# A change to a kernel

A Trainium2 kernel in raw Bass. Each change is traced through the code before it is run; then its result is given, and at the end why.

## The inputs

From the reference program:

~~~python
kernel_name = 'mk_sandwich_d2_jaxref_r8_a6d8a6'
~~~

The reference program's inputs, by name, type and shape:

~~~text
L0_attn_x: float32 [2, 512, 512]
L0_attn_wq: float32 [512, 512]
L0_attn_wk: float32 [512, 512]
L0_attn_wv: float32 [512, 512]
L0_attn_wo: float32 [512, 512]
L0_ffn_gate_w: float32 [1376, 512]
L0_ffn_up_w: float32 [1376, 512]
L0_ffn_down_w: float32 [512, 1376]
L0_ffn_gate_a: float32 [16, 512]
L0_ffn_gate_b: float32 [1376, 16]
L0_ffn_up_a: float32 [16, 512]
L0_ffn_up_b: float32 [1376, 16]
L0_ffn_down_a: float32 [16, 1376]
L0_ffn_down_b: float32 [512, 16]
L1_attn_Win: float32 [64, 512]
L1_attn_bin: float32 [64]
L1_attn_ln1_w: float32 [4, 64]
L1_attn_ln1_b: float32 [4, 64]
L1_attn_phz_re: float32 [4, 64]
L1_attn_phz_im: float32 [4, 64]
L1_attn_lc_re: float32 [4, 64]
L1_attn_lc_im: float32 [4, 64]
L1_attn_sc_lin: float32 [4, 64]
L1_attn_ln2_w: float32 [4, 64]
L1_attn_ln2_b: float32 [4, 64]
L1_attn_W1: float32 [4, 256, 64]
L1_attn_b1: float32 [4, 256]
L1_attn_W2: float32 [4, 64, 256]
L1_attn_b2: float32 [4, 64]
L1_attn_lnl_w: float32 [64]
L1_attn_lnl_b: float32 [64]
L1_attn_Wout: float32 [512, 64]
L1_attn_bout: float32 [512]
L1_ffn_w1: int32 [5504, 64]
L1_ffn_s1: float32 [11008]
L1_ffn_w2: int32 [5504, 64]
L1_ffn_s2: float32 [11008]
L1_ffn_w3: int32 [5504, 64]
L1_ffn_s3: float32 [11008]
~~~

## The kernel

This version passes the check below. Parts that the changes do not touch are left out, as marked.

~~~python
from collections import defaultdict
from contextlib import ExitStack
import concourse.bass as bass
from concourse import mybir
F32 = mybir.dt.float32
F32R = mybir.dt.float32r
BF16 = mybir.dt.bfloat16
I32 = mybir.dt.int32
ALU = mybir.AluOpType
ACT = mybir.ActivationFunctionType
AX_X = mybir.AxisListType.X
P = 128
B, S, D = 2, 512, 512
N = B * S
NT = N // P
TB = S // P
KD = D // P
H, HD = 32, 16
NPAIR = H // 2
F = 1376
HT = [(k * P, min(P, F - k * P)) for k in range((F + P - 1) // P)]
GROUPS = [(0, 4), (4, 8), (8, 11)]
RING = 5
STAGED = 6
CHUNKS = ((0, 4, 1, 5), (2, 6, 3, 7))
ORD = CHUNKS[0] + CHUNKS[1]
PROBS = 6
RANK = 16
GROUP4 = 64
C = 64
DEPTH, DFF = 4, 256
EPS = 1e-5
HALF = S // 2
TURN_LOW, TURN_HIGH = 32, 16
def sandwich(nc, a, out):
    es = ExitStack()
    sems = {}
    def sem(name):
        if name not in sems:
            sems[name] = es.enter_context(nc.semaphore(name))
        return sems[name]
    def sb(ctx, name, shape, dt=F32):
        return ctx.enter_context(nc.sbuf_tensor(name, shape, dt))
    with es:
# ... lines 45 to 48 left out
        xt_hi = sb(es, "xt_hi", [P, KD, N], F32R)
        xt_lo = sb(es, "xt_lo", [P, KD, N], F32R)
# ... lines 51 to 57 left out
        neghalf = sb(es, "neghalf", [P, 4])
        bnst = sb(es, "bnst", [P, 6])
        mv = sb(es, "mv", [P, 8, NT, 2])
        ve = sb(es, "ve", [P, 8, NT])
        rstd = sb(es, "rstd", [P, 8, NT])
        xn = sb(es, "xn", [P, 2, D])
        shifts = sb(es, "shifts", [P, 5, 2], I32)
        low_rows = sb(es, "low_rows", [P, 3])
# ... lines 66 to 69 left out
            w_hi = sb(at, "w_hi", [P, 3, KD, D], F32R)
            w_lo = sb(at, "w_lo", [P, 3, KD, D], F32R)
# ... lines 72 to 89 left out
                o_lo = sb(sub, "o_lo", [P, 2, KD, P], F32R)
        ff = ExitStack()
        with ff:
# ... lines 93 to 97 left out
            carry = sb(ff, "carry", [P, 4, DEPTH])
            negmean, shift_x, off = (sb(ff, name, [P, NT]) for name in ("negmean", "shift_x", "off"))
            off_tmp = sb(ff, "off_tmp", [P, 3, NT])
# ... lines 101 to 106 left out
            lora_x = sb(ff, "lora_x", [P, 2, D], F32R)
            lora_x_hi = sb(ff, "lora_x_hi", [P, D], F32R)
            turns = sb(ff, "turns", [P, DEPTH, 2, HALF])
            wd_hi = sb(ff, "wd_hi", [P, RING, D], F32R)
            wd_lo = sb(ff, "wd_lo", [P, RING, D], F32R)
            h_hi = sb(ff, "h_hi", [P, RING, D], F32R)
# ... lines 113 to 116 left out
            h_lo = sb(ff, "h_lo", [P, RING, D], F32R)
# ... lines 118 to 123 left out
            with ExitStack() as mx:
                g1 = sb(mx, "g1", [P, 2, B, HALF])
                ht, hb, hn, active, cos_in, sin_in, cos_out, sin_out = (
                    sb(mx, name, [P, HALF]) for name in ("ht", "hb", "hn", "active", "cos_in", "sin_in", "cos_out", "sin_out"))
                dscl = sb(mx, "dscl", [P, DEPTH, P])
# ... lines 129 to 136 stand in the diff
                b1 = sb(mx, "b1", [P, DEPTH, 2])
                last = sb(mx, "last", [P, 2])
                mbn = sb(mx, "mbn", [P, 4, 6])
# ... lines 140 to 149 stand in the diff
        ONE, TWO, TURN, FLIP, PV, PLACE, STACK, ALSO = range(8)
        FIRST_WO = [tau for tau in range(NT) if ORD[tau] < TB]
        THEN_WO = [tau for tau in range(NT) if ORD[tau] >= TB]
# ... lines 153 to 158 left out
        for m in range(-1, NQ + 1):
# ... lines 160 to 162 left out
            todo = [(TURN, int(m < 0), 0), (TURN, int(m < 0), 1), (STACK, stack, 0), (TWO, now_a, 0), (ONE, next_a, 3), (PLACE, now_b, 0),
# ... lines 164 to 170 left out
            if m == NQ - 1:
                todo = [(TWO, now_a, 0), (PLACE, now_b, 0), (TWO, now_a, 1), *first_wo(0, 0), (PV, m - 1, 3), (TWO, now_b, 0), *first_wo(0, 1),
# ... lines 173 to 181 left out
        RINGED = [e for e in PERIODS if e[0] in (ONE, TWO, FLIP)]
        nth = {}
        for what in (ONE, TWO, FLIP):
# ... lines 185 to 195 left out
        COMBOS = ((0, 0), (0, 1), (1, 0))
# ... lines 197 to 235 left out
        NM = len(HT)
        STEPS = [(s, ch, m) for s in (1, 3) for ch in range(2) for m in range(NM)]
        PRODUCTS = [(s, ch, m, g) for s, ch, m in STEPS for g in range(2)]
        TILES = [(s, ch, m, c) for s, ch, m in STEPS for c in range(3)]
# ... lines 240 to 252 left out
        plan, todo = {}, {}
        def put(engine, us, *event, after=(), rank=1, lag=0.15):
            plan[event] = (engine, us, after, rank, lag)
        def xn_free(s, tau):
# ... lines 257 to 262 stand in the diff
            if s == 2:
                return []
            if tau % TB >= 2:
                return [("xt_mix", 1, tau - 1)]
# ... lines 267 to 283 stand in the diff
            else:
# ... lines 285 to 314 stand in the diff
                    put("DVE", 0.3, "affine", ch, n + 1, k, after=(("h_turn", ch, n + 1, k),), rank=0)
# ... lines 316 to 329 stand in the diff
        def wout_bank_free(tau):
            return {1: [("gate", tau // TB, 2 * DEPTH - 1, 1, 1)], 3: [("xt_lo", 2, tau - 3)]}.get(tau % TB, [])
        last_main = [None]
        def main(us, *event, after=()):
            put("PE", us, *event, after=[*after, last_main[0]], rank=2, lag=0.0)
            last_main[0] = event
# ... lines 336 to 338 left out
        def weights(s, ch, m):
            n = STEPS.index((s, ch, m))
            for c in range(3):
                w = TILES.index((s, ch, m, c))
                free = [("w_lo",) + TILES[w - STAGED]] + [("d_keep", TILES[w - STAGED][2])] * (TILES[w - STAGED][3] == 2) if w >= STAGED else []
                put("SP", 0.6, "w_in", s, ch, m, c, after=free + ([("q_keep", m, c)] if s == 3 else []), lag=6.0 if s == 1 else 9.0)
                ready = ("w_in", s, ch, m, c)
                if c == 2 and s == 1 and ch == 0:
# ... lines 347 to 349 left out
                    ready = ("merge", m)
                if c < 2:
                    free = [("gate_up",) + STEPS[n - 2] + (c, 2)] if n >= 2 else []
# ... lines 353 to 372 stand in the diff
            for n, (j, m) in enumerate(order):
                tau = TB * ch + j
                start = []
                if (j, m) == next(e for e in order if e[0] == j):
                    before = ("part", s, tau - 2) if gq == 0 else ("sum", s, tau - 2) if gq == 1 else ("y_full", s, tau - 2)
                    if j < 2:
                        before = (EVICT[(gq - 1) % 3], s if gq or ch else 1, (TB * ch if gq else TB * ch - TB) + j + 2)
                        if gq == 0 and ch == 0 and s == 3:
                            before = ("y_full", 1, TB + j + 2)
# ... lines 382 to 390 left out
        def wo_product(n):
            tau = THEN_WO[n]
# ... lines 393 to 399 stand in the diff
            for m in range(NM):
                weights(s, ch, m)
# ... lines 402 to 407 left out
            for j in range(TB):
                boundary(s, TB * ch + j, ("y_full", s, TB * ch + j))
        for i in range(3):
# ... lines 411 to 423 stand in the diff
                wo_product(n - 1)
        wo_product(len(THEN_WO) - 1)
        for tau in range(NT):
            boundary(0, tau, ("y_wo", tau))
        for i in range(3):
# ... lines 429 to 437 stand in the diff
                put("DVE", 1.4, which, k, after=((which, k - 1), ("p_abs",) if which == "p_low" else ("p_low", 4)), rank=3)
        for l in range(DEPTH):
            for k in range(2):
# ... lines 441 to 458 stand in the diff
        FLOW, ends = [], {}
        idle = dict.fromkeys(("PE", "ACT", "DVE", "POOL", "SP"), 0.0)
        users = defaultdict(list)
        missing = {}
        for nth_put, (e, (engine, us, deps, rank, lag)) in enumerate(plan.items()):
            deps = {d for d in deps if d in plan}
            missing[e] = len(deps)
# ... lines 466 to 474 stand in the diff
            idle[engine] = begin + us
            ends[e] = begin + us
# ... lines 477 to 489 left out
        def after(engine, e, *producer):
            assert order_of[producer] < order_of[e], (e, producer)
            engine.wait_ge(sem(producer[0]), counted[producer])
# ... lines 493 to 499 left out
        def wout_bank(tau):
            return bank[(5, 6, 7, 5)[tau % TB]]
# ... lines 502 to 509 left out
        def by_batch(tile, k):
            return tile[:, steps_of(k)].rearrange("p (b c) -> p b c", b=B)
# ... lines 512 to 521 left out
        def _(sp):
# ... lines 523 to 541 left out
                    sp.dma_start(RAW[2], a["wo"].rearrange("(k p) n -> p k n", p=P)).then_inc(sem("wo_in"), 16)
# ... lines 543 to 545 left out
            def flow_step(e):
# ... lines 547 to 575 left out
                elif what == "q_in":
# ... lines 577 to 585 left out
                    else:
                        rows = slice(HT[m][0], HT[m][0] + n)
# ... lines 588 to 597 left out
                    else:
                        dst, src = full2[m, 0:n], src[0:n]
                    sp.dma_start(dst, src).then_inc(sem(f"quant_out{q % 2}"), 16)
# ... lines 601 to 607 stand in the diff
                elif what == "out":
                    t = ORD[i[0]]
                    after(sp, e, "x_sum", 3, i[0])
# ... lines 611 to 621 left out
        def _(pool):
            pool_steps = [0]
            def link(ins):
                pool_steps[0] += 1
                ins.then_inc(sem("pool_step"), 1)
                pool.wait_ge(sem("pool_step"), pool_steps[0])
# ... lines 628 to 664 left out
            def flow_step(e):
# ... lines 666 to 676 left out
                elif what == "w_lo":
# ... lines 678 to 685 left out
                    nc.gpsimd.tensor_tensor(lo, src, hi.bitcast(F32), ALU.subtract).then_inc(sem("w_lo"), 1)
                elif what == "h_lo":
                    s, ch, m = i
                    n, r = hid(m), STEPS.index((s, ch, m))
# ... lines 690 to 701 stand in the diff
                    steps = steps_of(i[2])
                    nc.gpsimd.tensor_tensor(sin_in[:, steps], active[:, steps], turns[:, i[1] // 2, 1, steps], ALU.mult).then_inc(sem("sin_in"), 1)
                elif what == "cos_out":
                    after(pool, e, "cos_scan", *i)
                    steps = steps_of(i[2])
                    nc.gpsimd.tensor_tensor(cos_in[:, steps], cos_out[:, steps], turns[:, i[1] // 2, 0, steps], ALU.mult).then_inc(sem("cos_out"), 1)
                elif what == "h_bias":
                    ch, n, k = i
                    after(pool, e, "h_conv", ch, n - 1, k)
                    nc.gpsimd.tensor_tensor(by_batch(hb, k), by_batch(ht, k), b2b[:, n // 2, :].unsqueeze(1).to_broadcast([P, B, C]), ALU.add).then_inc(sem("h_bias"), 1)
# ... lines 712 to 726 left out
        def _(act):
# ... lines 728 to 760 left out
            def flow_step(e):
# ... lines 762 to 770 left out
                elif what == "y_wo":
                    tau = i[0]
                    after(act, e, "wo", tau)
                    nc.scalar.activation(y[:, ORD[tau], :], wo_bank(tau), ACT.Copy).then_inc(sem("y_wo"), 1)
                elif what == "xn":
# ... lines 776 to 778 left out
                    if s == 0:
                        after(act, e, "wo", FIRST_WO[-1])
                    if s or tau >= 2:
# ... lines 782 to 787 stand in the diff
                    nc.scalar.activation(xt_hi[:, :, tau * P:(tau + 1) * P], xt_bank(s, tau).rearrange("p (k n) -> p k n", k=KD),
                                         ACT.Copy).then_inc(sem("xt_hi"), 1)
                elif what == "xt_mix":
# ... lines 791 to 794 left out
                    nc.scalar.activation(xt_mix[:, tau % 2, :, :], xt_bank(s, tau).rearrange("p (k n) -> p k n", k=KD),
                                         ACT.Copy).then_inc(sem("xt_mix"), 1)
# ... lines 797 to 802 left out
                    nc.scalar.activation(lora_x_hi[:, :], bank[5][:, :], ACT.Copy).then_inc(sem("lora_xh"), 1)
                elif what == "decay":
                    after(act, e, "p_abs")
                    nc.scalar.activation(pw[:, 3, :], pw[:, 2, :], ACT.Tanh).then_inc(sem("decay"), 1)
# ... lines 807 to 817 left out
                                             ACT.Copy).then_inc(sem("w_hi"), 1)
# ... lines 819 to 823 left out
                        nc.scalar.activation(wd_hi[0:n, r % RING, :], src[0:n], ACT.Copy).then_inc(sem("w_hi"), 1)
# ... lines 825 to 830 left out
                    nc.scalar.activation(sg[0:n, r % 2, :], bank[2 * r % 3][0:n, :], ACT.Silu).then_inc(sem("silu"), 1)
# ... lines 832 to 837 left out
                    nc.scalar.activation(h_hi[0:n, r % RING, :], hf[0:n, r % 2, :], ACT.Copy).then_inc(sem("h_hi"), 1)
# ... lines 839 to 841 left out
                    nc.scalar.activation(y[:, ORD[tau], :], bank[3 + tau % 2][:, :], ACT.Copy).then_inc(sem("part"), 1)
# ... lines 843 to 846 left out
                                         scale=chan[:, 0, n // 2:n // 2 + 1]).then_inc(sem("active"), 1)
# ... lines 848 to 851 left out
                                         bias=b1[:, n // 2, f:f + 1]).then_inc(sem("gate"), 1)
# ... lines 853 to 884 left out
        def _(dve):
            dve_steps = [0]
            def link(ins):
                dve_steps[0] += 1
                ins.then_inc(sem("dve_step"), 1)
                dve.wait_ge(sem("dve_step"), dve_steps[0])
# ... lines 891 to 931 left out
            def flow_step(e):
# ... lines 933 to 937 left out
                                            o_tile(tau, 0).bitcast(F32), ALU.subtract).then_inc(sem("o_lo"), 1)
# ... lines 939 to 960 left out
                elif what == "x_sum":
# ... lines 962 to 965 left out
                    if s < 3:
                        nc.vector.scalar_tensor_tensor(out=x[:, t, :], in0=src, scalar=rstd[:, n, tau:tau + 1], in1=x[:, t, :],
                                                       op0=ALU.mult, op1=ALU.add).then_inc(sem("x_sum"), 1)
                    else:
                        after(dve, e, "offsets", tau // TB)
                        link(nc.vector.scalar_tensor_tensor(out=off[:, tau:tau + 1], in0=mv[:, n, tau, 0:1], scalar=rstd[:, n, tau:tau + 1],
# ... lines 972 to 986 stand in the diff
                    nc.vector.tensor_tensor(xt_lo[:, :, tau * P:(tau + 1) * P], xt_bank(s, tau).rearrange("p (k n) -> p k n", k=KD),
                                            xt_hi[:, :, tau * P:(tau + 1) * P].bitcast(F32), ALU.subtract).then_inc(sem("xt_lo"), 1)
# ... lines 989 to 1000 left out
                    ins.then_inc(sem("side_lo"), 1)
                elif what == "lora_x":
# ... lines 1003 to 1006 left out
                    for g in range(2):
                        rows = slice(64 * g, 64 * g + 64)
                        ins = nc.vector.scalar_tensor_tensor(out=lora_x[rows, g, :], in0=lora_x_hi[rows, :].bitcast(F32), scalar=low_rows[rows, 1:2],
                                                             in1=bank[5][rows, :], op0=ALU.mult, op1=ALU.add)
                    ins.then_inc(sem("lora_x"), 1)
# ... lines 1012 to 1016 left out
                    nc.vector.tensor_tensor(raw[0:n, w % STAGED, :], raw[0:n, w % STAGED, :], bank[5][0:n, :], ALU.add).then_inc(sem("merge"), 1)
# ... lines 1018 to 1024 left out
                    nc.vector.tensor_tensor(hf[0:n, r % 2, :], sg[0:n, r % 2, :], bank[(2 * r + 1) % 3][0:n, :], ALU.mult).then_inc(sem("full"), 1)
# ... lines 1026 to 1034 left out
                                            ALU.add).then_inc(sem("sum" if what == "sum" else "y_full"), 1)
# ... lines 1036 to 1047 left out
                    ins.then_inc(sem("q_shift"), 1)
# ... lines 1049 to 1057 left out
                    nc.vector.tensor_tensor(w, w.bitcast(I32), scale, ALU.mult).then_inc(sem("q_scale"), 1)
                elif what == "p_sq":
                    dve.wait_ge(sem("chan_in"), 16)
# ... lines 1061 to 1065 left out
                    nc.vector.tensor_tensor(pw[:, 0, :], pw[:, 5, :], pw[:, 7, :], ALU.add).then_inc(sem("p_sq"), 1)
# ... lines 1067 to 1071 left out
                    nc.vector.tensor_tensor(pw[:, 2, :], pw[:, 5, :], pw[:, 1, :], ALU.mult).then_inc(sem("p_abs"), 1)
                    dve.wait_ge(sem("p_abs"), 1)
# ... lines 1074 to 1081 left out
                elif what == "turns":
# ... lines 1083 to 1092 left out
                    ins.then_inc(sem("turns"), 1)
                    dve.wait_ge(sem("turns"), counted[e])
                elif what == "scales":
                    dve.wait_ge(sem("chan_in"), 16)
                    after(dve, e, "side_lo", 2)
# ... lines 1098 to 1103 stand in the diff
                    dve.wait_ge(sem("mixer_in"), 160)
                    after(dve, e, "win", TB * ch + 2 * k + 1)
                    nc.vector.tensor_tensor(by_batch(ht, k), by_batch(bank[6], k), binb[:, :].unsqueeze(1).to_broadcast([P, B, C]),
                                            ALU.add).then_inc(sem("h_zero"), 1)
                elif what == "h_stats":
                    ch, n, k = i
                    after(dve, e, *(("h_zero", ch, k) if n == 0 else ("h_conv" if n % 2 else "h_mlp", ch, n - 1, k)))
                    for j in range(B * k, B * k + B):
                        ins = nc.vector.bn_stats(mbn[:, j, :], ht[:, j * C:(j + 1) * C])
                    link(ins)
# ... lines 1114 to 1130 stand in the diff
                    nc.vector.tensor_tensor(cos_in[:, steps], active[:, steps], turns[:, i[1] // 2, 0, steps], ALU.mult).then_inc(sem("cos_in"), 1)
                elif what in ("cos_scan", "sin_scan"):
# ... lines 1133 to 1147 left out
                                            ALU.mult).then_inc(sem("sin_out"), 1)
# ... lines 1149 to 1168 left out
                    nc.vector.tensor_scalar(active[:, steps_of(k)], turn_cols(k), w, bias, ALU.mult, ALU.add).then_inc(sem("affine"), 1)
# ... lines 1170 to 1216 left out
        def _(pe):
# ... lines 1218 to 1280 left out
            def flow_step(e):
# ... lines 1282 to 1300 left out
                    ins.then_inc(sem("o_turn"), 1)
# ... lines 1302 to 1311 left out
                                  lambda i, k: W[i][:, 0, k, :], range(KD)).then_inc(sem("wo"), 1)
# ... lines 1313 to 1319 left out
                    ins.then_inc(sem("xt"), 1)
                elif what == "win":
# ... lines 1322 to 1324 left out
                        pe.wait_ge(sem("mixer_in"), 160)
# ... lines 1326 to 1332 left out
                    ins.then_inc(sem("win"), 1)
                elif what == "lora_xa":
# ... lines 1335 to 1341 stand in the diff
                                  lambda i, k: XT[i][:, k, ch * 512:ch * 512 + 512], range(KD)).then_inc(sem("lora_xa"), 1)
                elif what == "merged":
                    m, n = i[0], hid(i[0])
# ... lines 1345 to 1349 left out
                    nc.tensor.matmul(bank[5][0:n, :], side_d[:, HT[m][0]:HT[m][0] + n], side_d[:, F:F + D], start=True, stop=True).then_inc(sem("merged"), 1)
                elif what == "gate_up":
                    s, ch, m, g, part = i
                    n, r = hid(m), STEPS.index((s, ch, m))
                    q = 2 * r + g
# ... lines 1355 to 1361 stand in the diff
                            after(pe, e, "y_wo", THEN_WO[-1])
                    if s == 1 and m == 0 and g == 0 and part == 2:
# ... lines 1364 to 1371 left out
                    ins.then_inc(sem("gate_up"), 1)
# ... lines 1373 to 1391 left out
                    ins.then_inc(sem("down"), 1)
# ... lines 1393 to 1395 left out
                    nc.tensor.transpose(turn_cols(k), hn[:, steps_of(k)], ident[:, :]).then_inc(sem("h_turn"), 1)
# ... lines 1397 to 1403 left out
                    nc.tensor.matmul(back_cols(k), sin_in[:, steps_of(k)], dscl[:, n // 2, :], start=False, stop=True).then_inc(sem("h_back"), 1)
                elif what == "up":
# ... lines 1406 to 1409 left out
                    for f in range(2):
                        for b in range(B):
                            rows = slice(C * b, C * b + C)
                            ins = nc.tensor.matmul(bank[5 + k + b][:, up_cols(k, f)], w1t[rows, n // 2, f * P:(f + 1) * P],
                                                   active[rows, steps_of(k)], start=True, stop=True)
                    ins.then_inc(sem("up"), 1)
                elif what == "h_down":
# ... lines 1417 to 1422 left out
                    ins.then_inc(sem("h_down"), 1)
                elif what == "wout":
                    tau = i[0]
# ... lines 1426 to 1435 stand in the diff
                    flow_step(g)
                elif what == TURN:
                    pe.wait_ge(sem("block_split"), 1 if g == 1 else halves)
# ... lines 1439 to 1487 left out
def kernel(**inputs):
# ... lines 1489 to 1493 left out
    A = {k: np.asarray(w) for k, w in inputs.items()}
    f32 = np.float32
    arr = {}
# ... lines 1497 to 1499 left out
        arr[n] = A["L0_attn_" + n][perm]
# ... lines 1501 to 1505 left out
        arr[name] = np.concatenate([halves, halves], 0).astype(ml_dtypes.bfloat16)
# ... lines 1507 to 1511 left out
    scale = 1.0 / np.sqrt(f32(HD))
    arr["rope_c"] = np.stack([c2 * scale, c2], 1).astype(f32)
    arr["rope_s"] = np.stack([s2 * scale, s2], 1).astype(f32)
    row = np.arange(P)
# ... lines 1516 to 1532 left out
    side = np.zeros((P, F + D), f32)
# ... lines 1534 to 1541 left out
        return np.concatenate([w, w], axis=1).reshape(rows, cols)
    arr["w13"] = np.stack([tiles(bytes_of(A["L1_ffn_" + n], F, D)) for n in ("w1", "w3")], 1)
    arr["w2"] = bytes_of(A["L1_ffn_w2"], D, F).T[:, perm]
    scales = []
# ... lines 1546 to 1555 left out
    arr["shifts"] = sh
    arr["win_t"] = A["L1_attn_Win"][:, perm].T.reshape(KD, P, C).transpose(1, 0, 2)
    w1 = A["L1_attn_W1"].transpose(2, 0, 1)
# ... lines 1559 to 1567 stand in the diff
    ch = np.stack([A["L1_attn_" + n].T for n in names], 1)
    arr["chan"] = np.concatenate([ch, ch], 0)
    arr["b1"] = A["L1_attn_b1"].reshape(DEPTH, 2, P).transpose(2, 0, 1)
# ... lines 1571 to 1584 left out
~~~

## The check

Each version is built for the chip and then run in the instruction-level simulator with its race detector on. The run must end, and the outputs must be finite and agree with the reference within bounds. A version can fail by a data race, a semaphore race, a deadlock, NaN or inf, wrong values, a read of memory that it has not written, or a refusal by the build. The simulator fills memory that was never written with NaN and refuses most reads of bytes that still belong to an earlier tile.

## Change 1, to the kernel above

~~~diff
--- before.py
+++ after.py
@@ -129,8 +129,8 @@
                 w1t = sb(mx, "w1t", [P, DEPTH, DFF])
                 w2t = sb(mx, "w2t", [P, DEPTH, 2, C])
                 wout = sb(mx, "wout", [P, D])
-                bout = sb(mx, "bout", [P, D])
-                first_row = sb(mx, "first_row", [P, P])
+                bout = sb(mx, "bout", [P, D], F32R)
+                one_rows = sb(mx, "one_rows", [P, P], F32R)
                 win = sb(mx, "win", [P, KD, C])
                 binb = sb(mx, "binb", [P, C])
                 b2b = sb(mx, "b2b", [P, DEPTH, C])
@@ -140,10 +140,16 @@
                 mmv = sb(mx, "mmv", [P, 4, 2])
                 var_eps = sb(mx, "var_eps", [P, 4])
                 inv_dev = sb(mx, "inv_dev", [P, 4])
+                less_mean = sb(mx, "less_mean", [P, 4])
+                shift_h = sb(mx, "shift_h", [P, 4])
             with ExitStack() as mx:
                 xt_mix = sb(mx, "xt_mix", [P, 2, KD, P])
+            with ExitStack() as bias:
+                sb(bias, "before_bias", [P, 1792])
+                bout_raw = sb(bias, "bout_raw", [P, D])
+                one_raw = sb(bias, "one_raw", [P, P])
             with ExitStack() as stage:
-                sb(stage, "before_stage", [P, 6912])
+                sb(stage, "before_stage", [P, 6920])
                 stage_w = sb(stage, "stage_w", [P, 2, D])
                 stage_s = sb(stage, "stage_s", [P, 2, D])
         block = es.enter_context(nc.Block())
@@ -257,6 +263,8 @@
             if tau % TB >= 2 or s == 0:
                 return ("xt", s, tau - 2)
             return ("xt", *((0, NT - 1), (2, TB - 1), (1, TB - 1), (1, NT - 1))[2 * s - 2 + tau // TB])
+        def turned_tiles(s, ch):
+            return [("xt_lo", s, TB * ch + j) for j in range(TB)]
         def xt_bank_free(s, tau):
             if s == 0:
                 return [("xt_lo", 0, tau - 2)] if tau >= 2 else []
@@ -267,17 +275,17 @@
             return [("xt_lo", 2, j) for j in range(TB)] if tau >= TB else [("xt_lo", 0, NT - 2), ("merge", NM - 1), ("lora_x", 1)] if tau == 0 else [("xt_lo", 0, NT - 1)]
         def boundary(s, tau, ready):
             ch, rank = tau // TB, int(s < 2)
-            put("DVE", 0.9, "y_stats", s, tau, after=(ready,), rank=rank)
-            put("POOL", 1.0, "y_rstd", s, tau, after=(("y_stats", s, tau),), rank=0)
-            put("DVE", 0.75 if s < 3 else 1.5, "x_sum", s, tau, after=(("y_rstd", s, tau),), rank=rank)
+            put("DVE", 1.0, "y_stats", s, tau, after=(ready,), rank=rank)
+            put("POOL", 0.9, "y_rstd", s, tau, after=(("y_stats", s, tau),), rank=0)
+            put("DVE", 0.78 if s < 3 else 1.8, "x_sum", s, tau, after=(("y_rstd", s, tau),), rank=rank)
             if s < 3:
-                put("DVE", 1.15, "x_stats", s, tau, after=(("x_sum", s, tau),), rank=rank)
+                put("DVE", 1.25, "x_stats", s, tau, after=(("x_sum", s, tau),), rank=rank)
                 put("POOL", 1.3, "x_rstd", s, tau, after=(("x_stats", s, tau),), rank=0)
-                put("ACT", 0.65, "xn", s, tau, after=(("x_rstd", s, tau), xn_free(s, tau), *([("wo", FIRST_WO[-1])] if s == 0 else [])))
-                put("PE", 1.0, "xt", s, tau, after=(("xn", s, tau), *xt_bank_free(s, tau)), rank=0)
+                put("ACT", 0.82, "xn", s, tau, after=(("x_rstd", s, tau), xn_free(s, tau), *([("wo", FIRST_WO[-1])] if s == 0 else [])))
+                put("PE", 0.7, "xt", s, tau, after=(("xn", s, tau), *xt_bank_free(s, tau)), rank=0)
                 if s == 1:
                     put("ACT", 0.65, "xt_mix", s, tau, after=(("xt", s, tau), ("win", tau - 2)), rank=0)
-                    put("PE", 0.9, "win", tau, after=(("xt_mix", s, tau), ("merge", NM - 1), ("lora_x", 1), *([("h_zero", ch, 0)] if tau % TB == 2 else [])), rank=0)
+                    put("PE", 1.05, "win", tau, after=(("xt_mix", s, tau), ("merge", NM - 1), ("lora_x", 1), *([("h_zero", ch, 0)] if tau % TB == 2 else [])), rank=0)
                 else:
                     put("ACT", 0.65, "xt_hi", s, tau, after=(("xt", s, tau),), rank=0)
                     put("DVE", 0.7, "xt_lo", s, tau, after=(("xt_hi", s, tau),), rank=rank)
@@ -285,30 +293,29 @@
                 put("SP", 0.5, "out", tau, after=(("x_sum", s, tau),))
         def norm(ch, n, k):
             source = (("h_zero", ch, k) if n == 0 else ("h_conv", ch, n - 1, k) if n % 2 else ("h_mlp", ch, n - 1, k))
-            put("DVE", 1.3, "h_stats", ch, n, k, after=(source,), rank=0)
+            put("DVE", 1.25, "h_stats", ch, n, k, after=(source,), rank=0)
             put("POOL", 1.15, "h_rstd", ch, n, k, after=(("h_stats", ch, n, k),), rank=0)
-            put("DVE", 0.28, "h_centre", ch, n, k, after=(("h_stats", ch, n, k),), rank=0)
-            put("DVE", 0.6, "h_norm", ch, n, k, after=(("h_rstd", ch, n, k), ("h_centre", ch, n, k)), rank=0)
+            put("ACT", 0.65, "h_norm", ch, n, k, after=(("h_rstd", ch, n, k),), rank=0)
             put("PE", 0.3, "h_turn", ch, n, k, after=(("h_norm", ch, n, k),), rank=0)
         def mixer(ch):
             for k in range(2):
-                put("DVE", 0.3, "h_zero", ch, k, after=[("win", TB * ch + 2 * k + b) for b in range(B)] + [("mixer_in",), ("turns", DEPTH - 1, 1)], rank=0)
+                put("DVE", 0.3, "h_zero", ch, k, after=[("win", TB * ch + 2 * k + b) for b in range(B)] + [("mixer_in",), ("bout_lo",), ("turns", DEPTH - 1, 1)], rank=0)
             for l in range(DEPTH):
                 n = 2 * l
                 for k in range(2):
                     norm(ch, n, k)
-                    put("ACT", 0.4, "active", ch, n, k, after=(("h_turn", ch, n, k),), rank=0)
+                    put("ACT", 0.47, "active", ch, n, k, after=(("h_turn", ch, n, k),), rank=0)
                     put("DVE", 0.4, "cos_in", ch, n, k, after=(("active", ch, n, k), ("turns", l, 1)), rank=0)
                     put("POOL", 0.6, "sin_in", ch, n, k, after=(("active", ch, n, k), ("turns", l, 1)), rank=0)
                     before = [("cos_scan", ch, n, 0), ("sin_scan", ch, n, 0), ("carry", n - 2)] if k else [("carry", n)] if ch else [("decay",)]
-                    put("DVE", 0.45, "cos_scan", ch, n, k, after=[("cos_in", ch, n, k)] + before, rank=0)
-                    put("DVE", 0.45, "sin_scan", ch, n, k, after=(("sin_in", ch, n, k), ("cos_scan", ch, n, k)), rank=0)
+                    put("DVE", 0.7, "cos_scan", ch, n, k, after=[("cos_in", ch, n, k)] + before, rank=0)
+                    put("DVE", 0.7, "sin_scan", ch, n, k, after=(("sin_in", ch, n, k), ("cos_scan", ch, n, k)), rank=0)
                     put("POOL", 0.6, "cos_out", ch, n, k, after=(("cos_scan", ch, n, k),), rank=0)
-                    put("DVE", 0.6, "sin_out", ch, n, k, after=(("sin_scan", ch, n, k),), rank=0)
-                    put("PE", 0.55, "h_back", ch, n, k, after=(("cos_out", ch, n, k), ("sin_out", ch, n, k), ("scales",)), rank=0)
+                    put("DVE", 0.45, "sin_out", ch, n, k, after=(("sin_scan", ch, n, k),), rank=0)
+                    put("PE", 0.65, "h_back", ch, n, k, after=(("cos_out", ch, n, k), ("sin_out", ch, n, k), ("scales",)), rank=0)
                     put("DVE", 0.28, "h_conv", ch, n, k, after=(("h_back", ch, n, k),), rank=0)
                 if ch == 0:
-                    put("DVE", 0.5, "carry", n, after=(("sin_out", ch, n, 1),), rank=1)
+                    put("DVE", 1.4, "carry", n, after=(("sin_out", ch, n, 1),), rank=1)
                 for k in range(2):
                     norm(ch, n + 1, k)
                     put("POOL", 0.6, "h_bias", ch, n + 1, k, after=(("h_conv", ch, n, k),))
@@ -316,14 +323,14 @@
                     put("PE", 0.7, "up", ch, n + 1, k, after=(("affine", ch, n + 1, k), *up_bank_free(ch, n + 1, k)), rank=0)
                     for f in range(2):
                         put("ACT", 0.45, "gate", ch, n + 1, k, f, after=(("up", ch, n + 1, k),), rank=0)
-                    put("PE", 0.9, "h_down", ch, n + 1, k, after=(("gate", ch, n + 1, k, 1),), rank=0)
+                    put("PE", 1.0, "h_down", ch, n + 1, k, after=(("gate", ch, n + 1, k, 1),), rank=0)
                     put("DVE", 0.28, "h_mlp", ch, n + 1, k, after=(("h_down", ch, n + 1, k), ("h_bias", ch, n + 1, k)), rank=0)
             n = 2 * DEPTH
             for k in range(2):
                 norm(ch, n, k)
                 put("DVE", 0.3, "affine", ch, n, k, after=(("h_turn", ch, n, k),), rank=0)
             for tau in range(TB * ch, TB * ch + TB):
-                put("PE", 1.0, "wout", tau, after=(("affine", ch, n, tau % TB // 2), *wout_bank_free(tau)), rank=0)
+                put("PE", 1.35, "wout", tau, after=(("bout_lo",), ("affine", ch, n, tau % TB // 2), *wout_bank_free(tau)), rank=0)
                 boundary(2, tau, ("wout", tau))
         def up_bank_free(ch, n, k):
             return [("gate", ch, n, 0, 1)] if k else [("gate", ch, n - 2, 1, 1)] if n > 2 else [("h_zero", ch, 1)]
@@ -353,20 +360,20 @@
                 else:
                     free = [last_down(*STEPS[n - RING])] if n >= RING else [("wo", THEN_WO[-1])]
                 put("ACT", 0.65, "w_hi", s, ch, m, c, after=free + [ready], rank=2)
-                put("POOL", 1.3, "w_lo", s, ch, m, c, after=(("w_hi", s, ch, m, c),), rank=2)
+                put("POOL", 1.4, "w_lo", s, ch, m, c, after=(("w_hi", s, ch, m, c),), rank=2)
         def products(s, ch, m):
             n = STEPS.index((s, ch, m))
             for g in range(2):
                 q = 2 * n + g
                 free = [(("silu", "full")[(q - 3) % 2],) + PRODUCTS[q - 3][:3]] if q >= 3 else [("y_wo", THEN_WO[-1])]
                 for part in range(3):
-                    start = [("w_lo", s, ch, m, g), ("xt_lo", s - 1, TB * ch + TB - 1), *free] if part == 0 else []
+                    start = [("w_lo", s, ch, m, g), *turned_tiles(s - 1, ch), *free] if part == 0 else []
                     main(0.235 * len(parts_of(s, part)), "gate_up", s, ch, m, g, part, after=start + [("lora_x", ch)] * (s == 1 and part == 2))
                 if g == 0:
                     put("ACT", 0.62, "silu", s, ch, m, after=(("gate_up", s, ch, m, 0, 2), *([("full",) + STEPS[n - 2]] if n >= 2 else [])), rank=0, lag=0.2)
             put("DVE", 0.69, "full", s, ch, m, after=(("silu", s, ch, m), ("gate_up", s, ch, m, 1, 2), *([("h_lo",) + STEPS[n - 2]] if n >= 2 else [])), rank=0)
             put("ACT", 0.65, "h_hi", s, ch, m, after=(("full", s, ch, m), *([last_down(*STEPS[n - RING])] if n >= RING else [])), rank=0)
-            put("POOL", 1.35, "h_lo", s, ch, m, after=(("h_hi", s, ch, m),), rank=0)
+            put("POOL", 1.45, "h_lo", s, ch, m, after=(("h_hi", s, ch, m),), rank=0)
         EVICT = ("part", "sum", "y_full")
         def down(s, ch, gq):
             order = down_order(gq)
@@ -393,7 +400,7 @@
             main(2.9, "wo", tau, after=[("o_lo", tau)] + ([("y_wo", THEN_WO[n - 2])] if n >= 2 else []))
             put("ACT", 0.65, "y_wo", tau, after=(("wo", tau),), rank=0)
         def lora_tokens(ch):
-            main(2.9, "lora_xa", ch, after=(("side_lo", 0), ("side_lo", 1), ("xt_lo", 0, TB * ch + TB - 1), ("merge", NM - 1 if ch else -1)))
+            main(2.9, "lora_xa", ch, after=(("side_lo", 0), ("side_lo", 1), *turned_tiles(0, ch), ("merge", NM - 1 if ch else -1)))
             put("ACT", 0.65, "lora_xh", ch, after=(("lora_xa", ch),) + ((("gate_up", 1, 0, NM - 1, 1, 2),) if ch else ()), rank=0)
             put("DVE", 1.5, "lora_x", ch, after=(("lora_xh", ch),), rank=0)
         def ffn(s, ch):
@@ -411,13 +418,13 @@
             put("SP", 0.6, "side_in", i, lag=6.0)
         put("SP", 0.5, "chan_in", lag=4.0)
         for n, tau in enumerate(FIRST_WO):
-            put("PE", 1.1, "o_turn", tau, after=[("o_lo", FIRST_WO[n - 1])] if n else [])
+            put("PE", 0.65, "o_turn", tau, after=[("o_lo", FIRST_WO[n - 1])] if n else [])
             put("ACT", 0.65, "o_hi", tau, after=(("o_turn", tau),))
             put("DVE", 0.7, "o_lo", tau, after=(("o_hi", tau),))
             put("PE", 2.9, "wo", tau, after=[("o_lo", tau)] + ([("y_wo", FIRST_WO[n - 1])] if n else []))
             put("ACT", 0.65, "y_wo", tau, after=(("wo", tau),), rank=0)
         for n, tau in enumerate(THEN_WO):
-            main(1.1, "o_turn", tau, after=(("o_lo", THEN_WO[n - 2] if n >= 2 else FIRST_WO[-1]), ("y_wo", FIRST_WO[-1])))
+            main(0.65, "o_turn", tau, after=(("o_lo", THEN_WO[n - 2] if n >= 2 else FIRST_WO[-1]), ("y_wo", FIRST_WO[-1])))
             put("ACT", 0.65, "o_hi", tau, after=[("o_turn", tau)] + ([("wo", THEN_WO[n - 2])] if n >= 2 else []), rank=0)
             put("DVE", 0.7, "o_lo", tau, after=(("o_hi", tau),), rank=0)
             if n:
@@ -429,9 +436,9 @@
             put("ACT", 1.0 if i else 0.65, "side_hi", i, after=(("side_in", i),), rank=1)
             put("DVE", 2.2 if i else 0.7, "side_lo", i, after=(("side_hi", i),), rank=2)
         lora_tokens(0)
-        put("DVE", 0.9, "p_sq", after=(("chan_in",), ("full", 1, 0, 1)), rank=3)
+        put("DVE", 2.8, "p_sq", after=(("chan_in",), ("full", 1, 0, 1)), rank=3)
         put("POOL", 1.0, "p_inv", after=(("p_sq",),), rank=3)
-        put("DVE", 0.5, "p_abs", after=(("p_inv",),), rank=3)
+        put("DVE", 2.4, "p_abs", after=(("p_inv",),), rank=3)
         put("ACT", 2.8, "decay", after=(("p_abs",),), rank=3)
         for which, steps in (("p_low", 5), ("p_high", 4)):
             for k in range(steps):
@@ -441,18 +448,20 @@
                 put("DVE", 2.2, "turns", l, k, after=(("p_high", 3), ("side_lo", 2), ("wo", THEN_WO[-1]), ("turns", l, k - 1), ("full", 1, 0, 3 + l)), rank=3)
         for q, (m, c) in enumerate(QUANT):
             put("SP", 1.0, "q_in", m, c, after=[("q_keep",) + QUANT[q - 2]] if q >= 2 else [("wo", THEN_WO[-1])], lag=6.0)
-            put("DVE", 0.78 if c < 2 else 1.4, "q_shift", m, c, after=(("q_in", m, c),), rank=3)
+            put("DVE", 0.85 if c < 2 else 1.7, "q_shift", m, c, after=(("q_in", m, c),), rank=3)
             put("DVE", 1.0, "q_scale", m, c, after=(("q_shift", m, c),), rank=3, lag=1.0)
             put("SP", 0.6, "q_keep", m, c, after=(("q_scale", m, c),), lag=5.0)
         ffn(1, 0)
         put("SP", 4.5, "mixer_in", after=(("merged", NM - 1),), lag=4.0)
-        put("DVE", 1.0, "scales", after=(("side_lo", 2), ("p_sq",), ("full", 1, 0, 8)), rank=3)
+        put("ACT", 1.0, "bout_hi", after=(("mixer_in",),), rank=1)
+        put("DVE", 0.75, "bout_lo", after=(("bout_hi",),), rank=1)
+        put("DVE", 3.2, "scales", after=(("side_lo", 2), ("p_sq",), ("full", 1, 0, 8)), rank=3)
         mixer(0)
         ffn(1, 1)
         mixer(1)
         ffn(3, 0)
-        put("DVE", 0.5, "offsets", 0, after=[("y_rstd", 2, tau) for tau in range(TB)], rank=1)
-        put("DVE", 0.5, "offsets", 1, after=[("y_rstd", 2, tau) for tau in range(TB, NT)], rank=1)
+        put("POOL", 1.2, "offsets", 0, after=[("y_rstd", 2, tau) for tau in range(TB)], rank=1)
+        put("POOL", 1.2, "offsets", 1, after=[("y_rstd", 2, tau) for tau in range(TB, NT)], rank=1)
         ffn(3, 1)
         for e in EARLY:
             plan[e] = (plan[e][0], 0.0, [d for d in plan[e][2] if d in EARLY], -1, 0.0)
@@ -466,9 +475,37 @@
             todo[e] = [0.0, rank, nth_put]
             for d in deps:
                 users[d].append(e)
+        URGENT = {}
+        def part_of(what, *i):
+            if what in ("q_in", "q_shift", "q_scale", "q_keep"):
+                return "dequant", 0, 0
+            if what in ("w_in", "w_hi", "w_lo"):
+                return "weights", i[0], i[1]
+            if what in ("gate_first", "gate_up", "silu", "full", "h_hi", "h_lo", "down"):
+                return "ffn", i[0], i[1]
+            if what in ("y_stats", "y_rstd", "x_sum", "x_stats", "x_rstd", "xn", "xt", "xt_hi", "xt_mix", "xt_lo"):
+                return "boundary", i[0], i[1] // TB
+            if what in ("win", "wout"):
+                return "boundary", 1 + (what == "wout"), i[0] // TB
+            if what in ("part", "sum", "y_full"):
+                return "evict", 0, 0
+            if what in ("merged", "merge", "d_keep", "lora_xa", "lora_xh", "lora_x"):
+                return "lora", 0, 0
+            if what == "carry" or what[0:2] == "p_" or what in ("bout_hi", "bout_lo", "turns", "scales", "decay", "offsets", "out", "mixer_in") or not i or what[0:4] == "side" or what[-2:] == "wo" or what[0:2] == "o_":
+                return "other", 0, 0
+            return "mixer", i[0], 0
+        to_end, unplaced = {}, {e: len(users[e]) for e in plan}
+        last_ones = [e for e in plan if not unplaced[e]]
+        while last_ones:
+            e = last_ones.pop()
+            to_end[e] = plan[e][1] + max((plan[e][4] + to_end[f] for f in users[e]), default=0.0)
+            for d in {d for d in plan[e][2] if d in plan}:
+                unplaced[d] -= 1
+                if not unplaced[d]:
+                    last_ones.append(d)
         ready = [e for e in plan if not missing[e]]
         while ready:
-            e = min(ready, key=lambda e: (max(todo[e][0], idle[plan[e][0]]), todo[e][1], todo[e][2]))
+            e = min(ready, key=lambda e: (max(todo[e][0], idle[plan[e][0]]), min(todo[e][1], 0), -to_end[e] - URGENT.get(part_of(*e), 0), todo[e][2]))
             ready.remove(e)
             engine, us, deps, rank, lag = plan[e]
             begin = max(todo[e][0], idle[engine])
@@ -601,7 +638,7 @@
                 elif what == "mixer_in":
                     after(sp, e, "merged", NM - 1)
                     for dst, name in ((win[:, :, :], "win_t"), (w1t[:, :, :], "w1_t"), (w2t[:, :, :, :], "w2_t"), (wout[:, :], "wout_t"),
-                                      (bout[:, :], "bout"), (first_row[:, :], "first_row"), (b1[:, :, :], "b1"), (last[:, :], "last")):
+                                      (bout_raw[:, :], "bout"), (one_raw[:, :], "one_rows"), (b1[:, :, :], "b1"), (last[:, :], "last")):
                         sp.dma_start(dst, a[name]).then_inc(sem("mixer_in"), 16)
                     sp.dma_start(binb[:, :], a["bin"].partition_broadcast(P)).then_inc(sem("mixer_in"), 16)
                     sp.dma_start(b2b[:, :, :].rearrange("p l c -> p (l c)"), a["b2"].partition_broadcast(P)).then_inc(sem("mixer_in"), 16)
@@ -690,12 +727,23 @@
                     after(pool, e, "h_hi", s, ch, m)
                     nc.gpsimd.tensor_tensor(h_lo[0:n, r % RING, :], hf[0:n, r % 2, :], h_hi[0:n, r % RING, :].bitcast(F32),
                                             ALU.subtract).then_inc(sem("h_lo"), 1)
+                elif what == "offsets":
+                    cols = slice(TB * i[0], TB * i[0] + TB)
+                    after(pool, e, "y_rstd", 2, TB * i[0] + TB - 1)
+                    terms = [off_tmp[:, k, cols] for k in range(3)]
+                    for k in range(3):
+                        ins = nc.gpsimd.tensor_tensor(terms[k], mv[:, 2 * k + 1, cols, 0], rstd[:, 2 * k + 1, cols], ALU.mult)
+                    link(ins)
+                    link(nc.gpsimd.tensor_tensor(off[:, cols], terms[0], terms[1], ALU.add))
+                    nc.gpsimd.tensor_tensor(off[:, cols], off[:, cols], terms[2], ALU.add).then_inc(sem("offsets"), 1)
                 elif what == "p_inv":
                     after(pool, e, "p_sq")
                     nc.gpsimd.tensor_tensor(pw[:, 1, :], pw[:, 0, :], neghalf[:, 0:4], ALU.pow).then_inc(sem("p_inv"), 1)
                 elif what == "h_rstd":
                     after(pool, e, "h_stats", *i)
-                    nc.gpsimd.tensor_tensor(inv_dev[:, B * i[2]:B * i[2] + B], var_eps[:, B * i[2]:B * i[2] + B], neghalf[:, 0:B], ALU.pow).then_inc(sem("h_rstd"), 1)
+                    both = slice(B * i[2], B * i[2] + B)
+                    link(nc.gpsimd.tensor_tensor(inv_dev[:, both], var_eps[:, both], neghalf[:, 0:B], ALU.pow))
+                    nc.gpsimd.tensor_tensor(shift_h[:, both], less_mean[:, both], inv_dev[:, both], ALU.mult).then_inc(sem("h_rstd"), 1)
                 elif what == "sin_in":
                     after(pool, e, "active", *i)
                     after(pool, e, "turns", i[1] // 2, 1)
@@ -782,6 +830,17 @@
                         after(act, e, *xn_free(s, tau))
                     nc.scalar.activation(xn[:, tau % 2, :], x[:, ORD[tau], :], ACT.Identity, bias=shift_x[:, tau:tau + 1],
                                          scale=rstd[:, n, tau:tau + 1]).then_inc(sem("xn"), 1)
+                elif what == "h_norm":
+                    k = i[2]
+                    after(act, e, "h_rstd", *i)
+                    for j in range(B * k, B * k + B):
+                        ins = nc.scalar.activation(hn[:, j * C:(j + 1) * C], ht[:, j * C:(j + 1) * C], ACT.Identity, bias=shift_h[:, j:j + 1],
+                                                   scale=inv_dev[:, j:j + 1])
+                    ins.then_inc(sem("h_norm"), 1)
+                elif what == "bout_hi":
+                    act.wait_ge(sem("mixer_in"), 160)
+                    nc.scalar.activation(one_rows[:, :], one_raw[:, :], ACT.Copy)
+                    nc.scalar.activation(bout[:, :], bout_raw[:, :], ACT.Copy).then_inc(sem("bout_hi"), 1)
                 elif what == "xt_hi":
                     s, tau = i
                     after(act, e, "xt", s, tau)
@@ -972,15 +1031,6 @@
                                                             in1=off[:, tau:tau + 1], op0=ALU.mult, op1=ALU.add))
                         link(nc.vector.tensor_scalar(y[:, t, :], y[:, t, :], rstd[:, n, tau:tau + 1], off[:, tau:tau + 1], ALU.mult, ALU.subtract))
                         nc.vector.tensor_tensor(x[:, t, :], x[:, t, :], y[:, t, :], ALU.add).then_inc(sem("x_sum"), 1)
-                elif what == "offsets":
-                    cols = slice(TB * i[0], TB * i[0] + TB)
-                    after(dve, e, "y_rstd", 2, TB * i[0] + TB - 1)
-                    terms = [off_tmp[:, k, cols] for k in range(3)]
-                    for k in range(3):
-                        ins = nc.vector.tensor_tensor(terms[k], mv[:, 2 * k + 1, cols, 0], rstd[:, 2 * k + 1, cols], ALU.mult)
-                    link(ins)
-                    link(nc.vector.tensor_tensor(off[:, cols], terms[0], terms[1], ALU.add))
-                    nc.vector.tensor_tensor(off[:, cols], off[:, cols], terms[2], ALU.add).then_inc(sem("offsets"), 1)
                 elif what == "xt_lo":
                     s, tau = i
                     after(dve, e, "xt_hi", s, tau)
@@ -1098,6 +1148,10 @@
                     for l in range(DEPTH):
                         ins = nc.vector.tensor_scalar(dscl[:, l, :], ident[:, :], chan[:, 6, l:l + 1], None, ALU.mult)
                     ins.then_inc(sem("scales"), 1)
+                elif what == "bout_lo":
+                    after(dve, e, "bout_hi")
+                    nc.vector.scalar_tensor_tensor(out=bout[:, :], in0=bout[:, :].bitcast(F32), scalar=low_rows[:, 1:2],
+                                                   in1=bout_raw[:, :], op0=ALU.mult, op1=ALU.add).then_inc(sem("bout_lo"), 1)
                 elif what == "h_zero":
                     ch, k = i
                     after(dve, e, "turns", DEPTH - 1, 1)
@@ -1114,17 +1168,8 @@
                     for j in range(B * k, B * k + B):
                         ins = nc.vector.bn_aggr(mmv[:, j, :], mbn[:, j, :])
                     link(ins)
+                    nc.vector.tensor_scalar(less_mean[:, B * k:B * k + B], mmv[:, B * k:B * k + B, 0], -1.0, None, ALU.mult)
                     nc.vector.tensor_scalar(var_eps[:, B * k:B * k + B], mmv[:, B * k:B * k + B, 1], EPS, None, ALU.add).then_inc(sem("h_stats"), 1)
-                elif what == "h_centre":
-                    k = i[2]
-                    nc.vector.tensor_tensor(by_batch(hn, k), by_batch(ht, k), mmv[:, B * k:B * k + B, 0:1].to_broadcast([P, B, C]),
-                                            ALU.subtract).then_inc(sem("h_centre"), 1)
-                elif what == "h_norm":
-                    k = i[2]
-                    after(dve, e, "h_rstd", *i)
-                    after(dve, e, "h_centre", *i)
-                    nc.vector.tensor_tensor(by_batch(hn, k), by_batch(hn, k), inv_dev[:, B * k:B * k + B].unsqueeze(2).to_broadcast([P, B, C]),
-                                            ALU.mult).then_inc(sem("h_norm"), 1)
                 elif what == "cos_in":
                     steps = steps_of(i[2])
                     after(dve, e, "active", *i)
@@ -1335,7 +1380,8 @@
                     ch = i[0]
                     for k in range(2):
                         after(pe, e, "side_lo", k)
-                    after(pe, e, "xt_lo", 0, TB * ch + TB - 1)
+                    for tile in turned_tiles(0, ch):
+                        after(pe, e, *tile)
                     if ch:
                         after(pe, e, "merge", NM - 1)
                     split_product(bank[5][:, :], lambda i, k: (lora_a_hi, lora_a_lo)[i][:, k, :],
@@ -1355,7 +1401,8 @@
                     if part == 0:
                         after(pe, e, "w_lo", s, ch, m, g)
                         if m == 0 and g == 0:
-                            after(pe, e, "xt_lo", s - 1, TB * ch + TB - 1)
+                            for tile in turned_tiles(s - 1, ch):
+                                after(pe, e, *tile)
                         if q >= 3:
                             after(pe, e, ("silu", "full")[(q - 3) % 2], *PRODUCTS[q - 3][:3])
                         elif q == 0:
@@ -1426,10 +1473,11 @@
                     k, b = tau % TB // 2, tau % B
                     rows = slice(C * b, C * b + C)
                     after(pe, e, "affine", tau // TB, 2 * DEPTH, k)
+                    after(pe, e, "bout_lo")
                     for free in wout_bank_free(tau):
                         after(pe, e, *free)
                     nc.tensor.matmul(wout_bank(tau), active[rows, steps_of(k)], wout[rows, :], start=True, stop=False)
-                    nc.tensor.matmul(wout_bank(tau), first_row[rows, :], bout[rows, :], start=False, stop=True).then_inc(sem("wout"), 1)
+                    nc.tensor.matmul(wout_bank(tau), one_rows[rows, :], bout[rows, :], start=False, stop=True).then_inc(sem("wout"), 1)
             for e in PERIODS:
                 what, g, i = e
                 if what == ALSO:
@@ -1559,9 +1607,9 @@
     arr["w1_t"] = np.concatenate([w1, w1], 0)
     arr["w2_t"] = A["L1_attn_W2"].transpose(0, 2, 1).reshape(DEPTH, 2, P, C).transpose(2, 0, 1, 3)
     arr["wout_t"] = np.concatenate([A["L1_attn_Wout"].T[:, perm]] * 2, 0)
-    row_of = np.arange(P)[:, None] % C == 0
+    row_of = (row[:, None] % C == 0) | (row[:, None] % C == RANK)
     arr["bout"] = np.where(row_of, A["L1_attn_bout"][perm], np.float32(0))
-    arr["first_row"] = np.broadcast_to(row_of, (P, P)).astype(f32)
+    arr["one_rows"] = np.broadcast_to(row_of, (P, P)).astype(f32)
     arr["bin"] = A["L1_attn_bin"]
     arr["b2"] = A["L1_attn_b2"].reshape(DEPTH * C)
     names = ("ln1_w", "ln1_b", "phz_re", "phz_im", "lc_re", "lc_im", "sc_lin", "ln2_w", "ln2_b", "b2")
~~~

### Trace

1. Hunks in order.
- Allocation: `bout` becomes F32R, `first_row` becomes `one_rows` F32R; `less_mean` and `shift_h` ([P,4]) join `mx`. A `bias` stack holds `bout_raw` and `one_raw` behind 1792 floats. `before_stage` goes 6912 to 6920.
- Helpers and planner: `turned_tiles` is new; costs change. `h_centre` goes, `h_norm` moves to ACT, `offsets` moves to POOL, and `bout_hi` and `bout_lo` are planned. Priority becomes `to_end`.
- SP: `mixer_in` loads `bout_raw` and `one_raw`.
- POOL: `offsets` arrives and `h_rstd` also writes `shift_h`.
- ACT: `h_norm` and `bout_hi` are new.
- DVE: `bout_lo` and `less_mean` arrive; `offsets`, `h_centre` and `h_norm` leave.
- PE: waits on all four turned tiles, and `wout` waits on `bout_lo`.
- Host: the row mask gains rows equal to 16 mod 64.

2. Are the bias staging bytes free? Offsets inside `mx`, in floats: `g1` 0..1024, `ht` 1024..1280, `hb` to 1536, `hn` to 1792, `active` to 2048, `cos_in` to 2304, `sin_in` to 2560. `bout_raw` covers 1792..2304 (`active`, `cos_in`); `one_raw` covers 2304..2432 (part of `sin_in`). `xt_mix` takes 0..1024, so it does not touch them. The first `active` write needs `h_turn`, `h_norm`, `h_rstd`, `h_stats` and `h_zero`. The plan puts `h_zero` after `("bout_lo",)`, both on DVE, whose queue is strict FIFO. `sin_in` waits on `active`. `one_raw` is read by `bout_hi` on ACT, ahead of ACT's `active`. These aliases close.

3. Is the bias count right? `mixer_in` starts eight looped DMAs plus two broadcasts, 10*16 = 160, and `bout_hi` waits for 160. The second activation increments `bout_hi`; ACT is FIFO, so `one_rows` is finished too. DVE waits on `bout_hi`, PE on `bout_lo`. `bout_lo` writes hi*low + raw. The fill of `low_rows` is left out; its use in `lora_x` with RANK = 16 fits a low part at row 16. Row 0 then gives hi and row 16 gives raw minus hi, and both are multiplied by 1. Both matmul operands are written as F32R by compute engines. Nothing visible fails.

4. Does the ACT `h_norm` have its inputs? DVE issues `less_mean`, then `var_eps` with the increment. POOL waits for `h_stats`, computes `inv_dev`, waits through `link`, then computes `shift_h = -mean*inv_dev` and increments `h_rstd`. ACT gives ht*inv_dev + shift_h, the same value as centre then scale. For k = 0 the columns are 0..1, for k = 1 they are 2..3. The next `ht` write, `h_conv`, follows `h_back`, `active` and `h_turn`, hence `h_norm`. For ch 0, n 8, `affine` on DVE waits on `h_turn`, so a later `h_zero(1, k)` in DVE order is behind it. It closes where that order holds, which the printed costs favour.

5. Is `offsets` on POOL legal? All operands are SBUF fp32. It waits for `y_rstd` of the last tile, on the semaphore POOL itself raises; `link` separates terms, sum and final sum. `x_sum` keeps `after(dve, e, "offsets", tau // TB)`. A changed tile order would weaken the single wait. It closes where the plan keeps the tile order.

6. Does the planner hang? Events are placed only after their dependencies, so each queue follows a topological order. The new real waits (`bout_hi`, `bout_lo`, `h_rstd`, `xt_lo`) have plan edges. `turned_tiles` removes the reliance on tile 3 being last. No cycle is visible.

7. Does `stage_w` still begin beyond `mx`? The list is fully printed. Floats: g1 1024, eight of 256 = 2048 (3072), dscl 512 (3584), w1t 1024 (4608), w2t 512 (5120), wout 512 (5632), bout 512 (6144), one_rows 128 (6272), win 256 (6528), binb 64 (6592), b2b 256 (6848), b1 8 (6856). Then last 2, mbn 24, mmv 8, var_eps 4, inv_dev 4.
Unpadded, the old end is 6898 and the new one 6906; 6920 would clear it.
With each tensor padded to 32 bytes (8 floats): last ends at 6864, mbn 6888, mmv 6896, var_eps 6904, inv_dev 6912. The old end is exactly the old constant 6912. The new tensors then stand at 6912..6920 (`less_mean`) and 6920..6928 (`shift_h`, bytes used 6920..6924). `stage_w` begins at 6920, on top of `shift_h`.
Padding of raw `sbuf_tensor` is not printed and the Trainium skill does not say; the exact match of 6912 points to 32-byte padding, and SBUF slots in pools are padded to 32 bytes per partition.

8. If they overlap, are they live together? `stage_w` and `stage_s` lie past `mx` rather than inside it, which only makes sense if they are used while the mixer runs. Their users' lines are left out; the `q_in` chain fits two slots ("`q_keep` of q-2"). `q_in` has 6 us lag, then shift, scale, and `q_keep` with 5 us lag, so around 8 us per item on two slots. QUANT feeds all `w_in` of s = 3 and runs into `mixer(0)`. Slot 0 would be filled by a DMA over `shift_h` columns 0..3. From q = 2 on `q_in` itself waits only for `q_keep` of q-2; no wait of its own names POOL `h_rstd` or ACT `h_norm`. Two unordered accesses to the same bytes would be a data race, ahead of any wrong number.

9. Weighing. Steps 2 to 6 leave no fault in the printed lines. Step 7 is the one serious risk: growth of two tensors by 8 floats fits only if tensors are packed below 32 bytes, while the old constant equals the padded end exactly. The forecast is a data race between the dequantisation staging and `shift_h`, with a pass left possible if the allocator packs tightly.

Verdict before the run: it fails with a data race (chance of passing: 42 in 100).

### Result

The version read memory that it had not written, or went out of bounds.

~~~text
RuntimeError: Attempt to read data for sbuf tensor stage_w (id: 104) accessed memory that's potentially conflicting with
  - shift_h (line 43, 
~~~

## Trying a fix

Step 7 found it: with 32-byte padding `shift_h` stands at floats 6920..6928, and `before_stage` of 6920 puts `stage_w` on it. The message names both tensors before it is cut. The repair must start the staging behind `mx`'s padded end, at 6928.

~~~diff
--- before.py
+++ after.py
@@ -150,5 +150,5 @@
                 one_raw = sb(bias, "one_raw", [P, P])
             with ExitStack() as stage:
-                sb(stage, "before_stage", [P, 6920])
+                sb(stage, "before_stage", [P, 6928])
                 stage_w = sb(stage, "stage_w", [P, 2, D])
                 stage_s = sb(stage, "stage_s", [P, 2, D])
~~~

`inv_dev` ends at 6912, `less_mean` at 6920 and `shift_h` at 6928, so a spacer of 6928 floats clears them all, and `stage_s` moves along with `stage_w`. The staging now ends 32 bytes higher per partition; the total is not printed, so a refusal for space is possible. A second fault, such as an order that the new priorities no longer give, may also have been hidden. Neither shows in the printed lines, so a pass is favoured. Chance of passing: 82 in 100.

The patched version failed with a data race.

~~~text
RaceCondition: Single-core race (core 0)
READ(g1) without proper synchronization with prior op WRITE(g1) which is Activation instruction #371, but this READ is only synchronized with Activation instructions through #370.
Prior Instruction I-3156 : ACT Activation wait:S[up]>=1 out=[dt.float32@g1_set:[[1024, 128], [256, 2], [1, 128]]] in=[dt.float32@psum_set+2816:[[4096, 128], [512, 2], [1, 128]], dt.float32@b1_set:[[8, 128], [1, 1]], 1, 0] func=ActivationFunctionType.Silu  update:S[gate]++1
Current Instruction I-9751 :  PE Matmult wait:S[gate]>=1 out=[dt.float32@psum_set+2688:[[4096, 128], [1, 64]]] in=[dt.float32@w2t_set:[[512, 128], [1, 64]], dt.float32@g1_set:[[1024, 128], [1, 128]]] start_tensor_calc=True stop_tensor_calc=False tile_size=(128, 128) tile_position=(0, 0) 
~~~

### A second try, on top of the first

The allocation conflict no longer shows; another fault does. `h_down` reads `g1` after `gate` reaches 1, which covers Activation #370; #371, biased by `b1` column 0, is `gate` with f = 0. In the plan only `h_down` and bank waits use f = 1, and nothing uses f = 0. Both become ready together after `up`. Change 1's `-to_end` key therefore places f = 1 first, and the count 1 leaves out f = 0. The old key followed `nth_put`. A plan edge from f = 0 to f = 1 restores the order on ACT for `h_down` and for both bank-free helpers, whose waits are likely on f = 1. `h_zero` and `offsets` also wait for one last member although their plan lists all, so each should wait for every member.

~~~diff
--- before.py
+++ after.py
@@ -323,5 +323,5 @@
                     put("PE", 0.7, "up", ch, n + 1, k, after=(("affine", ch, n + 1, k), *up_bank_free(ch, n + 1, k)), rank=0)
                     for f in range(2):
-                        put("ACT", 0.45, "gate", ch, n + 1, k, f, after=(("up", ch, n + 1, k),), rank=0)
+                        put("ACT", 0.45, "gate", ch, n + 1, k, f, after=[("up", ch, n + 1, k)] + [("gate", ch, n + 1, k, 0)] * f, rank=0)
                     put("PE", 1.0, "h_down", ch, n + 1, k, after=(("gate", ch, n + 1, k, 1),), rank=0)
                     put("DVE", 0.28, "h_mlp", ch, n + 1, k, after=(("h_down", ch, n + 1, k), ("h_bias", ch, n + 1, k)), rank=0)
@@ -730,5 +730,6 @@
                 elif what == "offsets":
                     cols = slice(TB * i[0], TB * i[0] + TB)
-                    after(pool, e, "y_rstd", 2, TB * i[0] + TB - 1)
+                    for tau in range(TB * i[0], TB * i[0] + TB):
+                        after(pool, e, "y_rstd", 2, tau)
                     terms = [off_tmp[:, k, cols] for k in range(3)]
                     for k in range(3):
@@ -1157,5 +1158,6 @@
                     after(dve, e, "turns", DEPTH - 1, 1)
                     dve.wait_ge(sem("mixer_in"), 160)
-                    after(dve, e, "win", TB * ch + 2 * k + 1)
+                    for b in range(B):
+                        after(dve, e, "win", TB * ch + 2 * k + b)
                     nc.vector.tensor_tensor(by_batch(ht, k), by_batch(bank[6], k), binb[:, :].unsqueeze(1).to_broadcast([P, B, C]),
                                             ALU.add).then_inc(sem("h_zero"), 1)
~~~

With f = 0 placed before f = 1 on the in-order ACT queue, every count for f = 1 covers both halves of `g1`. The new edge points forward and closes no cycle, and the added waits name producers that the plan already places earlier. The edge shifts planned times, so other choices of the list may move. The remaining risk is a left-out wait that still leans on the order of `nth_put`, such as one in the dequantisation chain. Chance of passing: 70 in 100.

The patched version passed the check.

The check passes: with the other hunks in place, no race on `g1` remains, though the patched version was not run on a chip. The `gate` edge cures it and gives up the free order of the halves. No run tested the `h_zero` and `offsets` waits alone. The first forecast's "Neither shows in the printed lines" is false: the `gate` put and the new key were printed.

## Why change 1 failed

Two rules decide. The first is the check's own: most reads of bytes that still belong to another tile are refused. Before the change, the spacer equalled the rounded end of `mx`, and that alone kept the staging clear. The run with the spacer moved behind the new rounded end confirms it.

The second is that a wait for a count covers only the increments placed up to the event that it names. `after` takes that count from the planned order, so one wait can stand for a group only if the plan holds the named member last. At equal ready time and rank, `nth_put` did that by the order of the `put` calls. The change ranked by `to_end`, which favours the member with users, and no edge held the other in front.

A chip would likely be harmed by the overlap (not run). POOL's write of `shift_h` lands in the staged data, or staged data replaces the shift that ACT's `h_norm` uses as bias. The printed plan has no dependency between `q_in` and `h_rstd`. The message as printed does not name the instruction that reads `stage_w`.

The trace in hindsight. Step 7 found the overlap and its arithmetic. Step 8 went wrong on the form of the failure: "a data race, ahead of any wrong number". It never weighed the stated check, which "refuses most reads of bytes that still belong to an earlier tile". `mx` and `stage` are separate `ExitStack` scopes placed over the same bytes, so a tensor of one reading bytes held by a tensor of the other is exactly that case.

Step 7 also treated the padding as open, although its own count gave the passing constant 6912 exactly under rounding and 6898 without it. That match deserved more weight than a 42 percent chance of passing. Its phrase "bytes used 6920..6924" means floats; in bytes, counted from the start of `mx`, the columns cover 27680 to 27696 in each partition.

Step 6 checked the new sort key only for a hang and for the turned tiles. It did not ask which other waits leaned on the old tie-break, so step 9's "Steps 2 to 6 leave no fault in the printed lines" was wrong. The `put` of `gate`, the `put` of `h_down` that lists f = 1 alone, and the new key were all printed. The patched version needed an edge there as well as the larger spacer.

To carry over. When tensors are added to one scope and a hand-written spacer places another scope behind it, add up the ends with each small tensor rounded to 32 bytes, as the old constant and this message support, and compare with the spacer. Where the bytes of two scopes overlap, weigh the checker's refusal of a read of another tile's bytes as well as a race. When a planner's priority changes, look for every wait that names one member of a group, and ask which edge, rather than which tie-break, places that member last. Where none does, add one or wait for every member.
